# Expert FFN blocks: sharing the low-half subtraction of the hidden rows between VectorE and GpSimd, and a new schedule for splitting the expert weights

A Trainium2 kernel in raw Bass, reviewed for correctness before it was run.

## The reference

~~~python
import numpy as np
import jax
import jax.numpy as jnp
def _softmax(x, axis=-1):
    return jax.nn.softmax(x, axis=axis)
def _gelu(x):
    return jax.nn.gelu(x, approximate=True)
def _silu(x):
    return jax.nn.silu(x)
def _sigmoid(x):
    return jax.nn.sigmoid(x)
def _layernorm(x, axis=-1, eps=1e-05):
    m = jnp.mean(x, axis=axis, keepdims=True)
    v = jnp.var(x, axis=axis, keepdims=True)
    return (x - m) / jnp.sqrt(v + eps)
def _scatter_add(tgt, idx, src, axis=0):
    return tgt.at[idx].add(src)
def _segment_sum(src, seg, n):
    return jax.ops.segment_sum(src, seg, n)
kernel_name = 'mk_xattn_ffn_d2_seqx_r4_5a370c'
def setup_inputs(seed: int=0):
    np.random.seed(seed)
    _w = jnp.asarray
    def _rec_inputs():
        import jax
        import jax.numpy as jnp
        _rk = jax.random.key(seed)
        x = -0.0003929 + 0.9999 * jax.random.normal(jax.random.fold_in(_rk, 1), (32, 128, 256), jnp.float32)
        _lenS = 128 - jax.random.randint(jax.random.fold_in(_rk, 7), (32,), 0, max(1, 128 // 4) + 1, jnp.int32)
        _lenS2 = 128 - jax.random.randint(jax.random.fold_in(_rk, 8), (32,), 0, max(1, 128 // 4) + 1, jnp.int32)
        _ctx_1024P = jax.random.normal(jax.random.fold_in(_rk, 11), (32, 16, 256), jnp.float32)
        _ctx_1024c = jax.random.dirichlet(jax.random.fold_in(_rk, 511), 0.3 * jnp.ones((16,), jnp.float32), (32, 128))
        _ctx_1024t = jnp.einsum('bsk,bkd->bsd', _ctx_1024c, _ctx_1024P)
        _ctx_1024t = _ctx_1024t * jax.lax.rsqrt(jnp.mean(jnp.square(_ctx_1024t)) + 1e-12) * 0.953939
        ctx_1024 = 2.81802e-05 + 1.00001 * (_ctx_1024t + 0.3 * jax.random.normal(jax.random.fold_in(_rk, 611), (32, 128, 256), jnp.float32))
        _validS = jnp.arange(128)[None, :] < _lenS[:, None]
        _validS2 = jnp.arange(128)[None, :] < _lenS2[:, None]
        _causal = jnp.tril(jnp.ones((128, 128), dtype=bool))
        mask_BxS_bk1 = jnp.broadcast_to(_validS[:, :], (32, 128))
        return (x, ctx_1024, mask_BxS_bk1)
    x, ctx_1024, mask_BxS_bk1 = _rec_inputs()
    def _L0_xattn_setup():
        import jax, jax.numpy as jnp
        import numpy as np
        B, L, D = (4, 1024, 256)
        key = jax.random.key(seed)
        k1, k2 = jax.random.split(key)
        Q = jax.random.normal(k1, (B, L, D), dtype=jnp.float32)
        K = jax.random.normal(k2, (B, L, D), dtype=jnp.float32)
        return {'Q': Q, 'K': K}
    _L0_xattn_all = _L0_xattn_setup()
    _L0_xattn_in = {k: v for k, v in _L0_xattn_all.items() if k in ()}
    del _L0_xattn_all
    def _L0_ffn_setup():
        import jax, jax.numpy as jnp
        import numpy as np
        TOP_K = 2
        key = jax.random.key(seed)
        k1, k2, k3, k4 = jax.random.split(key, 4)
        B, T, D, H, E = (2, 512, 256, 512, 8)
        x = jax.random.normal(k1, (B, T, D), dtype=jnp.float32)
        w12 = jax.random.normal(k2, (E, 2 * H, D), dtype=jnp.float32) * D ** (-0.5)
        w3 = jax.random.normal(k3, (E, D, H), dtype=jnp.float32) * H ** (-0.5)
        gate_w = jax.random.normal(k4, (E, D), dtype=jnp.float32) * D ** (-0.5)
        return {'x': x, 'w12': w12, 'w3': w3, 'gate_w': gate_w}
    _L0_ffn_all = _L0_ffn_setup()
    _L0_ffn_in = {k: v for k, v in _L0_ffn_all.items() if k in ('w12', 'w3', 'gate_w')}
    del _L0_ffn_all
    def _L1_xattn_setup():
        import jax, jax.numpy as jnp
        import numpy as np
        B, S, D = (16, 512, 256)
        NEG_BIG = 1000000000.0
        key0 = jax.random.key(seed)
        kq, kk, kv, km = jax.random.split(key0, 4)
        query = jax.random.normal(kq, (B, S, D), dtype=jnp.float32)
        key = jax.random.normal(kk, (B, S, D), dtype=jnp.float32)
        value = jax.random.normal(kv, (B, S, D), dtype=jnp.float32)
        mask = jax.random.randint(km, (B, S), 0, 2).astype(jnp.bool_)
        return {'query': query, 'key': key, 'value': value, 'mask': mask}
    _L1_xattn_all = _L1_xattn_setup()
    _L1_xattn_in = {k: v for k, v in _L1_xattn_all.items() if k in ()}
    del _L1_xattn_all
    def _L1_ffn_setup():
        import jax, jax.numpy as jnp
        import numpy as np
        EPS = 1e-05
        def rmsnorm(x):
            var = jnp.mean(jnp.square(x), axis=-1, keepdims=True)
            return x * jax.lax.rsqrt(var + 1e-06)
        def activation_quant(x):
            scale = 127.0 / jnp.clip(jnp.max(jnp.abs(x), axis=-1, keepdims=True), EPS, None)
            return jnp.clip(jnp.round(x * scale), -128, 127) / scale
        def weight_quant(w):
            scale = 1.0 / jnp.clip(jnp.mean(jnp.abs(w)), EPS, None)
            return jnp.clip(jnp.round(w * scale), -1, 1) / scale
        def bitlinear(x, w, b):
            xn = rmsnorm(x)
            xq = xn + jax.lax.stop_gradient(activation_quant(xn) - xn)
            wq = w + jax.lax.stop_gradient(weight_quant(w) - w)
            return jnp.einsum('bsi,oi->bso', xq, wq) + b
        key = jax.random.key(seed)
        k1, k2, k3 = jax.random.split(key, 3)
        B, S, D, H = (4, 512, 256, 1024)
        x = jax.random.normal(k1, (B, S, D), dtype=jnp.float32)
        w1 = jax.random.normal(k2, (H, D), dtype=jnp.float32) * D ** (-0.5)
        b1 = jnp.zeros((H,), dtype=jnp.float32)
        w2 = jax.random.normal(k3, (D, H), dtype=jnp.float32) * H ** (-0.5)
        b2 = jnp.zeros((D,), dtype=jnp.float32)
        return {'x': x, 'w1': w1, 'b1': b1, 'w2': w2, 'b2': b2}
    _L1_ffn_all = _L1_ffn_setup()
    _L1_ffn_in = {k: v for k, v in _L1_ffn_all.items() if k in ('w1', 'b1', 'w2', 'b2')}
    del _L1_ffn_all
    return {'x': x, 'ctx_1024': ctx_1024, 'mask_BxS_bk1': mask_BxS_bk1, 'L0_ffn_w12': _L0_ffn_in['w12'], 'L0_ffn_w3': _L0_ffn_in['w3'], 'L0_ffn_gate_w': _L0_ffn_in['gate_w'], 'L1_ffn_w1': _L1_ffn_in['w1'], 'L1_ffn_b1': _L1_ffn_in['b1'], 'L1_ffn_w2': _L1_ffn_in['w2'], 'L1_ffn_b2': _L1_ffn_in['b2']}
def reference(x, ctx_1024, mask_BxS_bk1, L0_ffn_w12, L0_ffn_w3, L0_ffn_gate_w, L1_ffn_w1, L1_ffn_b1, L1_ffn_w2, L1_ffn_b2):
    import jax
    import jax.numpy as jnp
    def _L0_xattn_ref(Q, K):
        import jax, jax.numpy as jnp
        import numpy as np
        B, L, D = (4, 1024, 256)
        scores = jnp.einsum('btd,bsd->bts', K, K)
        Lq = Q.shape[1]
        mask = jnp.tril(jnp.ones((Lq, Lq), dtype=scores.dtype))
        scores = scores * mask[None, :, :]
        Q_proj = jnp.einsum('bts,bsd->btd', scores, Q)
        return Q + Q_proj
    def _L0_ffn_ref(x, w12, w3, gate_w):
        import jax, jax.numpy as jnp
        import numpy as np
        TOP_K = 2
        E = gate_w.shape[0]
        H = w3.shape[-1]
        scores = jnp.einsum('btd,ed->bte', x, gate_w)
        topk_scores, topk_idx = jax.lax.top_k(scores, TOP_K)
        topk_probs = jax.nn.softmax(topk_scores, axis=-1)
        total_probs = jnp.sum(jax.nn.one_hot(topk_idx, E, dtype=topk_probs.dtype) * topk_probs[..., None], axis=-2)
        h12 = jnp.einsum('btd,ehd->bteh', x, w12)
        h1, h2 = (h12[..., :H], h12[..., H:])
        hidden = jax.nn.silu(h1) * h2
        expert_out = jnp.einsum('bteh,edh->bted', hidden, w3)
        y = jnp.sum(total_probs[..., None] * expert_out, axis=-2)
        return y
    def _L1_xattn_ref(query, key, value, mask):
        import jax, jax.numpy as jnp
        import numpy as np
        B, S, D = (16, 512, 256)
        NEG_BIG = 1000000000.0
        d = query.shape[-1]
        scale = 1.0 / jnp.sqrt(jnp.asarray(d, dtype=query.dtype))
        e = jnp.einsum('bid,bjd->bij', query, key) * scale
        m = mask.astype(query.dtype)[:, :, None]
        e = e - (1.0 - m) * NEG_BIG
        a = jax.nn.softmax(e, axis=-1)
        return jnp.einsum('bij,bjd->bid', a, value)
    def _L1_ffn_ref(x, w1, b1, w2, b2):
        import jax, jax.numpy as jnp
        import numpy as np
        EPS = 1e-05
        def rmsnorm(x):
            var = jnp.mean(jnp.square(x), axis=-1, keepdims=True)
            return x * jax.lax.rsqrt(var + 1e-06)
        def activation_quant(x):
            scale = 127.0 / jnp.clip(jnp.max(jnp.abs(x), axis=-1, keepdims=True), EPS, None)
            return jnp.clip(jnp.round(x * scale), -128, 127) / scale
        def weight_quant(w):
            scale = 1.0 / jnp.clip(jnp.mean(jnp.abs(w)), EPS, None)
            return jnp.clip(jnp.round(w * scale), -1, 1) / scale
        def bitlinear(x, w, b):
            xn = rmsnorm(x)
            xq = xn + jax.lax.stop_gradient(activation_quant(xn) - xn)
            wq = w + jax.lax.stop_gradient(weight_quant(w) - w)
            return jnp.einsum('bsi,oi->bso', xq, wq) + b
        h = bitlinear(x, w1, b1)
        h = jax.nn.gelu(h, approximate=False)
        return bitlinear(h, w2, b2)
    x = x + _L0_xattn_ref(_layernorm(x, axis=-1), ctx_1024)
    x = x + _L0_ffn_ref(_layernorm(x, axis=-1), L0_ffn_w12, L0_ffn_w3, L0_ffn_gate_w)
    x = x + _L1_xattn_ref(_layernorm(x, axis=-1), ctx_1024, ctx_1024, mask_BxS_bk1)
    x = x + _L1_ffn_ref(_layernorm(x, axis=-1), L1_ffn_w1, L1_ffn_b1, L1_ffn_w2, L1_ffn_b2)
    return x
_drawn_inputs = setup_inputs
def setup_inputs(seed=0):
    import zlib
    import numpy as np
    out = dict(_drawn_inputs(seed))
    spreads = {'L1_ffn_b1': (0.0, 2.0), 'L1_ffn_b2': (0.0, 2.0)}
    factors = {'L0_ffn_w12': 8.0,
     'L0_ffn_w3': 8.0,
     'L0_ffn_gate_w': 8.0,
     'L1_ffn_w1': 64.0,
     'L1_ffn_w2': 64.0}
    for name, (base, spread) in spreads.items():
        noise = np.random.default_rng([zlib.crc32(name.encode()), seed]).standard_normal(out[name].shape)
        drawn = base * np.exp(spread * noise) if base else spread * noise
        out[name] = jnp.asarray(drawn.astype(out[name].dtype))
    for name, factor in factors.items():
        out[name] = (out[name] * factor).astype(out[name].dtype)
    return out
~~~

## The kernel before

This version passed the check below.

Parts that the change does not touch are left out, as marked.

~~~python
from contextlib import ExitStack
from functools import partial
from itertools import islice
import concourse.bass as bass
from concourse import mybir
ALU = mybir.AluOpType
ACT = mybir.ActivationFunctionType
DT = mybir.dt
F32, F32R, F16, BF16 = DT.float32, DT.float32r, DT.float16, DT.bfloat16
I32, U32, U8 = DT.int32, DT.uint32, DT.uint8
AX_X = mybir.AxisListType.X
P = 128
T = 32
D = 256
DC = D // P
E = 8
H = 512
HC = H // P
F = 1024
FC = F // P
Q = 4
NQ = T // Q
R = 2 * Q
NR = T // R
NB = 2 * T + E - 1
REGION = T * P + P
SPARE = E * REGION
Z_ROWS = SPARE + (E - 1) * P
ZP = 14
HANDED = 8
ZW = 2 * D + 8
PAD = NB * P
TOKENS = PAD + 2 * T * P
SOON = 20
NB1 = 32
EARLY = 16
KEPT = 48
ROWS_AT, SUMS_AT, NORMS_AT = (56, 58, 63, 67), 54, 64
WEIGH = 8
ZB = 4
READ = 8
LN_EPS = 1e-5
RMS_EPS = 1e-6
QUANT_EPS = 1e-5
NEG_BIG = 1e9
Z_SCALE = 1024.0
ROUND = 1.5 * 2.0 ** 23
LOW_MID = 0x4600
ROUND_LOW = ROUND + LOW_MID
LOW_STEP = 256.0
LOW_OFFSET = 6.0
RSQRT_SEED = 0x5F3759DF
HUGE = 3e38
def after(eng, sem, count):
    if not (isinstance(count, int) and count <= 0):
        eng.wait_ge(sem, count)
def apart(eng, sem, count):
    if isinstance(count, int):
        after(eng, sem, count)
    else:
        eng.wait_ge(sem, count)
        eng.nop(nofuse=True)
class Chain:
    def __init__(self, eng, sem, start):
        self.eng, self.sem, self.start, self.n = eng, sem, start, 0
    def post(self, ins):
        ins.then_inc(self.sem, 1)
        self.n += 1
    def join(self):
        self.eng.wait_ge(self.sem, self.start + self.n)
    def link(self, ins):
        self.post(ins)
# ... lines 73 to 106 left out
VARIANCE_N = 8
RSQRT_N = 11
# ... lines 109 to 113 left out
def build(nc, x, turned, c_rows, c_turned, mask, w12, w3, gate, w1, b1, w2, b2, out):
    z_rows = nc.dram_tensor("z_rows", (Z_ROWS, ZW // 2), I32, kind="Internal").ap()
    token_rows = nc.dram_tensor("rows_of_tokens", (TOKENS, D), F32, kind="Internal").ap()
    b1_rows = nc.dram_tensor("b1_part_rows", (2, F), F32, kind="Internal").ap()
    whole = ExitStack()
    with whole:
        def sbw(name, shape, dt):
            return whole.enter_context(nc.sbuf_tensor(name, shape, dt))
        def sem(name):
            return whole.enter_context(nc.semaphore(name))
        PS = whole.enter_context(nc.psum_tensor("banks", [P, 8, 512], F32))
# ... lines 125 to 131 left out
        def sbm(name, shape, dt):
            return moe.enter_context(nc.sbuf_tensor(name, shape, dt))
# ... lines 134 to 144 left out
        with nc.Block() as block:
# ... lines 146 to 162 left out
            def _(dve):
                first_layer[4](dve)
                second_layer[4](dve)
def raw_of(W, at):
    flat = W.rearrange("p s a c h -> p s (a c h)").bitcast(F32)
    return flat[:, at, :].rearrange("p s n -> p (s n)")
def part_of(W, at, part):
    return W[:, at, part, :, :].rearrange("p s c h -> p (s c h)")
def layer0(nc, beside, sem, sbm, PS, X1, ident, ident16, rowmask, zp, W12, W3, blk_slot, blk_row,
           blk_scale, z_rows, token_rows, xd, turned, gate, mask, w12, w3):
# ... lines 173 to 184 left out
    rows = []
    def block_values(eng, table, j, most):
        _, found = nc.values_load_multi_w_load_instructions(
            table[0:1, j:min(j + READ, NB)], engines=(eng,), min_val=0, max_val=most,
            skip_runtime_bounds_check_because="sums of counts that are at most the number of rows or experts")
        return found
    st = ExitStack()
    with st:
        def sb(name, shape, dt=F32):
            return st.enter_context(nc.sbuf_tensor(name, shape, dt))
# ... lines 195 to 197 left out
        g = sb("hidden_T", [P, H])
        gh = sb("hidden_T_high", [P, 2, H], F16)
        gl = sb("hidden_T_low", [P, 2, H], F16)
        cT = win[:, :, :, :, :].rearrange("p u a c h -> p (u a c h)").bitcast(F32).rearrange("p (t d) -> p t d", t=2 * Q)
        junk = zturn[:, :, :, :].rearrange("p z c t -> p (z c t)").bitcast(BF16).rearrange("p (n d) -> p n d", n=2)
# ... lines 203 to 228 left out
        order = sb("slots_by_rank", [P, 2 * E], I32)
        late_work = work[:, 2 * D + 2 * E:2 * D + 2 * E + 4 * (T - SOON) * E].rearrange("p (k t e) -> p k t e", k=4, e=E)
        y = work[:, 0:Q * (D + E)].rearrange("p (u d) -> p u d", u=Q)
        z = work[:, Q * (D + E):Q * (D + E) + 2 * D].rearrange("p (u d) -> p u d", u=2)
# ... lines 233 to 242 left out
        LG = sb("logits", [P, T, E])
# ... lines 244 to 253 left out
        w_in = [sem(f"w_of_expert_in{e}") for e in range(E)]
        gm_in = sem("gate_and_mask_in")
        ones_made, made, set_up = sem("ones_made"), sem("constants_made"), sem("set_up")
        x_stat, y_made, norms_made = sem("x_stat"), sem("y_made"), sem("norms_made")
        sc_made, sm_made, qp_made, x1_made, x1_stat = (sem(n) for n in (
            "scores_made", "scores_masked", "qproj_made", "x1_made", "x1_stat"))
        z_made, zh_made, zl_made, lg_made = (sem(n) for n in (
            "z_made", "z_high_made", "z_low_made", "logits_made"))
        g_summed, xg_made, xg_kept, yg_made, gap_made = (sem(n) for n in (
            "gate_summed", "x_by_gate_made", "x_by_gate_kept", "y_by_gate_made", "gaps_scaled"))
        picked, ranked, put, tables = sem("picked"), sem("ranked"), sem("places_put"), sem("block_tables")
        spread_made = sem("block_values_spread")
        scattered = [sem(f"z_scattered{k}") for k in range(ZP)]
        tails = sem("tails_zeroed")
        exped, told_put = sem("gap_exped"), sem("told_put")
        squared, totalled, scaled = sem("moe_w_squared"), sem("moe_w_totalled"), sem("moe_w_scaled")
        w_high, w_low = sem("w12_and_w3_high"), sem("w_low")
        z_in = [sem(f"z_turned{n}") for n in range(ZB)]
        h1_made, h2_made, s_made, g_made = (sem("moe_" + n) for n in ("h1", "h2", "silu", "hidden"))
        win_made = sem("moe_w12_of_block")
        gh_made, gl_made, yo_made, ye_made = (sem("moe_" + n) for n in ("hidden_high", "hidden_low", "y", "ye"))
        told_got, weighed = sem("told_got"), sem("rows_weighed")
        handed = [sem(f"rows_handed{k}") for k in range(HANDED)]
        all_handed = sem("all_rows_handed")
        SCALE = 13
        FIRST_LINKS, SECOND_LINKS = 17, 19
        SET_UP = 9
        NORM, LATE_NORM = 17, VARIANCE_N + RSQRT_N + 3
        PICK, PUT = 13, 7
        MADE = 18
        ORDERED, SPREAD1, TABLE1 = 16, 25, 29
        SPREAD2, TABLE2 = TABLE1 + 28, TABLE1 + 32
        TAILS = 16 * (E + 2)
        batches = ((0, 4, None, None), (4, 8, None, None), (8, 14, 0, 4), (14, 20, 4, 8), (20, 26, 8, 14),
                   (26, 32, 14, 20), (32, 32, 20, 32))
        batch_step = {1: 1, 2: 6, 3: 10, 4: 16, 5: 22}
        spans, col_x, col_z, batch_x, batch_z = [], {}, {}, {}, {}
        n = 0
        for b, (x0, x1, z0, z1) in enumerate(batches):
            lo = n
            for t in range(x0, x1):
                col_x[t], batch_x[t], n = n, b, n + 1
            for t in range(z0 or 0, z1 or 0):
                col_z[t], batch_z[t], n = n, b, n + 1
            spans.append((lo, n))
        x_stat_step = {0: (4, 8), 2: (8, 9), 3: (9, 11), 4: (11, 12), 5: (12, 14), 6: (14, 16), 7: (16, 17), 8: (17, 18),
                       9: (18, 20), 10: (20, 21), 11: (21, 22), 12: (22, 23), 13: (23, 24), 14: (24, 26)}
        x_stat_step.update({t - 11: (t, t + 1) for t in range(26, T)})
        z_step = {t: t + 7 if t < 8 else t + 9 for t in range(SOON)}
        z_tiles = {s0: [t for t in z_step if z_step[t] == s0] for s0 in range(T + 1)}
        late_z = {t - 10: t for t in range(SOON, T)}
        ROUTES = ((0, 4), (4, 8), (8, 14), (14, 20), (20, 32))
        route_end = [t1 for t0, t1 in ROUTES]
        LAST = len(ROUTES) - 1
        SOON_ROUTES = route_end.index(SOON) + 1
        pieces = []
        for t0, t1 in ROUTES:
            cuts = [t0] + [t for t in range(t0 + 1, t1) if t % ZP == 0] + [t1]
            pieces.append(list(zip(cuts[:-1], cuts[1:])))
        pieces_done = [sum(len(p) for p in pieces[:r + 1]) for r in range(len(ROUTES))]
        route_of = {t: r for r, (t0, t1) in enumerate(ROUTES) for t in range(t0, t1)}
        SPARE_BANK = 5
        UP_BANKS = (1, 2, 3, 4, 0)
        rank_bank = [7] * LAST + [SPARE_BANK]
        w12_step = {0: 0, 3: 1, 5: 2, 8: 3, 10: 4, 12: 5, 14: 6, 16: 7}
        w3_step = {2: 0, 4: 1, 7: 2, 9: 3, 11: 4, 13: 5, 15: 6, 17: 7}
        x_step = {1: 4, 4: 5, 7: 6, 10: 7}
        w12_square = {5: 0, 8: 1, 11: 2, 14: 3, 16: 4, 18: 5, 21: 6, 23: 7}
        w3_square = {6: 0, 9: 1, 12: 2, 15: 3, 17: 4, 19: 5, 22: 6, 24: 7}
        TOTAL_STEP = 25
        TABLE_STEP = 27
        LOWS = ((0, 0, 768), (0, 768, 1536), (0, 1536, 2048), (1, 0, 256), (1, 256, 1024))
        NLOW = len(LOWS)
        HIGHS = ((0, 0, 1024), (0, 1024, 2048), (1, 0, 1024))
        high_step = {28: (0, 0), 29: (0, 1), 31: (1, 0)}
        low_step = {29: ((0, 0),), 30: ((0, 1), (0, 2))}
        high_at = {4 * k - 7 + n: (k, n) for k in range(2, E) for n in range(3)}
        low_at = {0: ((1, 2),), 1: ((1, 3), (1, 4))}
        for k in range(2, E):
            low_at.update({4 * k - 6: ((k, 0),), 4 * k - 5: ((k, 1),), 4 * k - 4: ((k, 2), (k, 3)), 4 * k - 3: ((k, 4),)})
        RANK_AT, EXP_AT, PUT_AT, TABLE_AT, SPREAD_AT = 8, 9, 10, 13, 22
        MOVED = [32 * len(range(k, T, ZP)) for k in range(ZP)]
        def moved(j):
            return 16 * (j // HANDED) + 16
        def kept_at(j):
            return j % T if j < KEPT else EARLY + j % (T - EARLY)
        def kept_before(j):
            return j - T if j < KEPT + T - EARLY else j - (T - EARLY)
        def up_bank(j, half):
            return PS[:, UP_BANKS[(2 * j + half) % len(UP_BANKS)], :]
        def z_of(t):
            return z[:, t % 2, :] if t < SOON else late_z3[:, t % 3, :]
        def normed(b):
            return NORM * (b + 1) if b < len(batches) - 1 else NORM * b + LATE_NORM
        def x_row(t):
            return X1[:, t, :]
        def raw(kind, at):
            return raw_of((W12, W3)[kind], at)
        def part(kind, at, which):
            return part_of((W12, W3)[kind], at, which)
        def slots_by_rank(eng):
            _, found = nc.values_load_multi_w_load_instructions(
                order[0:1, :], engines=(eng,), min_val=0, max_val=E,
                skip_runtime_bounds_check_because="numbers of experts, or of the slot beside theirs")
            return [bass.ds(n, 1) for n in found[E:]], [bass.ds(n, 1) for n in found[0:E]]
        def sync(sp):
# ... lines 360 to 402 left out
            for k in range(ZP):
                sp.wait_ge(scattered[k], 32 * len(range(k, SOON, ZP)))
            for j in range(ZB):
                load(j)
# ... lines 407 to 411 left out
            for j in range(ZB, NB):
# ... lines 413 to 417 left out
                if j == NB1 - 2 * ZB:
                    sp.wait_ge(tables, TABLE1 + 1)
                    _, tail = nc.values_load_multi_w_load_instructions(
                        tail_row[0:1, :], engines=(mybir.EngineType.SP,), min_val=0, max_val=SPARE - P,
                        skip_runtime_bounds_check_because="a region's first row and its count of rows, at most the number of rows")
                    for e in range(E):
                        sp.dma_start(z_rows[bass.ds(tail[e], P), :], zeros).then_inc(tails, 16)
# ... lines 425 to 435 left out
                if j % READ == 0:
                    after(sp, weighed, WEIGH * (j // READ))
                    for n in range(j, min(j + READ, NB)):
                        load_told(n)
        def gpsimd(pool):
# ... lines 441 to 478 left out
            def hand_out(j):
                pool.wait_ge(weighed, WEIGH * (j // READ + 1))
                pool.wait_ge(ye_made, j + 1)
                after(pool, handed[j % HANDED], moved(j - HANDED) if j >= HANDED else 0)
                pool.indirect_dma_start(token_rows[:, :], bass.IndirectOffsetOnAxis(ap=dest[:, j:j + 1], axis=0),
                                        X1[:, kept_at(j), :], None, compute_op=ALU.add).then_inc(handed[j % HANDED], 16)
            def late_norms():
                b = len(batches) - 1
                lo, hi = spans[b]
                pool.wait_ge(norms_made, NORM * b)
                pool.wait_ge(x1_stat, batches[b][3])
                ch = Chain(pool, norms_made, NORM * b)
                m, gap, vr, r, u = (a[:, lo:hi] for a in (msum, mdif, var, rst, tmp))
                for _ in variance(pool, ch, stt[:, lo:hi, :], m, gap, vr, 1.0, LN_EPS):
                    pass
                for _ in rsqrt_small(pool, ch, r, vr, u, gap):
                    pass
                ch.post(pool.tensor_scalar(m, m, -1.0, None, ALU.mult))
                ch.link(pool.tensor_tensor(nsc[:, lo:hi], r, unit[:, lo:hi], ALU.mult))
                ch.post(pool.tensor_tensor(nbi[:, lo:hi], m, nsc[:, lo:hi], ALU.mult))
                assert ch.n == LATE_NORM, ch.n
            def low_late_z(t):
                pool.wait_ge(zl_made, t)
                pool.wait_ge(zh_made, t + 1)
                pool.tensor_tensor(zp[:, t % ZP, D // 2:D].bitcast(F16), z_of(t), zp[:, t % ZP, 0:D // 2].bitcast(F16), ALU.subtract)\
                    .then_inc(zl_made, 1)
            for t in range(SOON):
                scatter(t)
            late_norms()
            low_late_z(SOON)
            for t in range(SOON, T):
                if t + 1 < T:
                    low_late_z(t + 1)
                scatter(t)
            for k in range(ZP):
                pool.wait_ge(scattered[k], MOVED[k])
            pool.sem_inc(tails, 16)
            for g0 in range(NQ):
                pool.wait_ge(rows_in[g0], 32)
            pool.wait_ge(zeroed, 16 * NQ)
            for j in range(NB):
                hand_out(j)
                if j == NORMS_AT:
                    beside["norms"](pool)
            for j in range(NB - HANDED, NB):
                pool.wait_ge(handed[j % HANDED], moved(j))
            pool.sem_inc(all_handed, 1)
        def scalar(act):
            a = nc.scalar
            def square(e, n, count):
                after(act, squared, count - 1)
                act.wait_ge(w_in[e], 32)
                at = slice(e, e + 1)
                a.activation(junk[:, count % 2, :], raw(0, at)[:, n * 2 * H:(n + 1) * 2 * H] if n < 2 else raw(1, at), ACT.Square, accum_out=ss[:, 3 * e + n:3 * e + n + 1]).then_inc(squared, 1)
            def high_w(k, kind):
                after(act, w_low, NLOW * k - (3, 0)[kind] if k else 0)
                a.activation(part(kind, to[k], 0), raw(kind, own_slot[k]), ACT.Copy,
                             scale=by_rank[:, 7 + kind, k:k + 1]).then_inc(w_high, 1)
# ... lines 537 to 547 left out
            def make_z(t):
                after(act, zl_made, t - 1 if t < SOON else t - 2)
                act.wait_ge(norms_made, normed(batch_z[t]))
                c = col_z[t]
# ... lines 552 to 566 left out
            def round_g(j, u):
                after(act, yo_made, j - 1)
                act.wait_ge(g_made, j + 1)
                a.activation(gh[:, u, :], g[:, :], ACT.Copy).then_inc(gh_made, 1)
            def keep_y(j, u):
                if j < T:
                    act.wait_ge(rows_in[j // Q], 32)
                else:
                    n = kept_before(j)
                    act.wait_ge(handed[n % HANDED], moved(n))
                act.wait_ge(weighed, WEIGH * (j // READ + 1))
                act.wait_ge(yo_made, j + 1)
                a.activation(X1[:, kept_at(j), :], PS[:, 6 + u, 0:D], ACT.Copy, scale=weight[:, j:j + 1]).then_inc(ye_made, 1)
            count = 0
# ... lines 581 to 605 left out
            for j in range(NB):
# ... lines 607 to 619 left out
                if j == 0:
                    high_w(1, 1)
                if j in high_at:
                    high_part(*high_at[j])
            beside["q"](act)
            keep_y(NB - 1, (NB - 1) % 2)
        def tensor(pe):
# ... lines 627 to 668 left out
            def spread_out(again):
                n = NB - NB1 if again else NB1
                pe.wait_ge(tables, SPREAD2 if again else SPREAD1)
                pe.matmul(PS[:, SPARE_BANK if again else 6, 0:6 * n], ones[0:n, :], spread_of(again)[0:n, :, :].rearrange("p c j -> p (c j)"),
                          start=True, stop=True).then_inc(spread_made, 1)
            def may_go_up(j):
                if j < NB:
                    pe.wait_ge(win_made, j + 1)
                    after(pe, s_made, j - 1)
                    after(pe, g_made, j - 2)
                    pe.wait_ge(z_in[j % ZB], 16 * (j // ZB) + 16)
            def up(j, u):
                for half, done in ((0, h1_made), (1, h2_made)):
                    if j == 0 and half == 1:
                        pe.wait_ge(x1_made, T - 1)
                        pe.wait_ge(lg_made, T - 1)
                    for hc in range(HC):
                        at = half * H + hc * P
                        n = 0
                        for c in range(DC):
                            for zpart, wp in ((0, 0), (1, 0), (0, 1)):
                                k = zpart * DC + c
                                mm = pe.matmul(up_bank(j, half)[:, hc * P:(hc + 1) * P],
                                               win[:, u, wp, c, at:at + P], zturn[:, j % ZB, k, :],
                                               start=(n == 0), stop=(n == 3 * DC - 1))
                                n += 1
                    mm.then_inc(done, 1)
            def down(j, u, e):
                pe.wait_ge(gl_made, j + 1)
                after(pe, ye_made, j - 1)
                n = 0
                for c in range(HC):
                    for gg, wp in ((gh, 1), (gh, 0), (gl, 0)):
                        mm = pe.matmul(PS[:, 6 + u, 0:D], gg[:, u, c * P:(c + 1) * P],
                                       W3[:, e, wp, c, :].rearrange("p a d -> p (a d)"),
                                       start=(n == 0), stop=(n == 3 * HC - 1))
                        n += 1
                        if n == 3 * HC - 2:
                            may_go_up(j + 3)
                mm.then_inc(yo_made, 1)
            pe.wait_ge(made, MADE)
            pe.wait_ge(gm_in, 32)
            for c in range(DC):
                mm = pe.matmul(PS[:, 7, 0:E], ones[:, :], gT[:, c, :], start=(c == 0), stop=(c == DC - 1))
            mm.then_inc(g_summed, 1)
            pe.wait_ge(set_up, SET_UP)
            for s0 in range(T + 1):
                if s0 - 3 in route_end:
                    rank(route_end.index(s0 - 3))
                if s0 < T:
# ... lines 719 to 752 left out
        def spread_of(again):
            n = NB - NB1 if again else NB1
            home = work[:, 2 * E * T:] if again else s[:, E * T:]
            return home[:, 0:6 * n].rearrange("p (c j) -> p c j", c=6)
        def vector(dve):
# ... lines 758 to 792 left out
            def norms(b):
# ... lines 794 to 802 left out
                ch.post(v.tensor_tensor(m, s_in[:, :, 1], s_in[:, :, 4], ALU.add))
                ch.post(v.tensor_tensor(gap, s_in[:, :, 1], s_in[:, :, 4], ALU.subtract))
                ch.post(v.tensor_tensor(vr, s_in[:, :, 2], s_in[:, :, 5], ALU.add))
                yield
# ... lines 807 to 884 left out
            def low_w(k, n):
# ... lines 886 to 888 left out
                else:
                    dve.wait_ge(w_high, 4 + 3 * (k - 2) + (1 if n == 0 else 2 + kind))
                after(dve, w_low, NLOW * k - (3, 2, 2, 0, 0)[n] if k else 0)
                v.scalar_tensor_tensor(out=part(kind, to[k], 1)[:, c0:c1], in0=raw(kind, own_slot[k])[:, c0:c1],
                                       scalar=by_rank[:, 7 + kind, k:k + 1], in1=part(kind, to[k], 0)[:, c0:c1],
                                       op0=ALU.mult, op1=ALU.subtract).then_inc(w_low, 1)
            def route_work(r):
                if r == LAST:
# ... lines 897 to 966 left out
            def tell_tails():
                dve.wait_ge(put, PUT * len(ROUTES))
                v.tensor_copy(tail_row[:, :], next_row[:, len(ROUTES) % 2, :]).then_inc(tables, 1)
            def block_tables():
                n = NB1
# ... lines 972 to 1024 left out
                ch.join()
                ch.post(v.tensor_tensor(lead[:, 0:E], blocks, bend, ALU.subtract))
                ch.post(v.tensor_tensor(hot[:, 0:E], own_j[:, 0:1].broadcast_to([P, E]), bend, ALU.is_ge))
                ch.post(v.tensor_scalar(lead[:, E:E + 1], bend[:, E - 1:E], -1.0, None, ALU.mult))
# ... lines 1029 to 1032 left out
                ch.join()
                ch.post(v.tensor_scalar(taken, lead[:, 0:E], float(NB1), 0.0, ALU.add, ALU.max))
                ch.post(v.tensor_reduce(found, hot[:, 0:E], AX_X, ALU.add))
                yield
# ... lines 1037 to 1039 left out
                ch.post(v.tensor_tensor(hot, exp_e[:, 0:E + 1], found.broadcast_to([P, E + 1]), ALU.is_equal))
                ch.post(v.tensor_tensor(taken, taken, blocks, ALU.min))
                yield
                ch.join()
# ... lines 1044 to 1066 left out
            def late_tables():
                n = NB - NB1
                K = 2 * E
# ... lines 1070 to 1082 left out
                ch = Chain(dve, tables, TABLE1 + 1)
                dve.wait_ge(put, PUT * len(ROUTES))
                ch.post(v.tensor_tensor(counts, next_row[:, :, :], exp_base[:, 0:E].unsqueeze(1).broadcast_to([P, 2, E]),
                                        ALU.subtract))
                yield
                for k in range(2):
# ... lines 1089 to 1103 left out
                ch.join()
                ch.post(v.tensor_tensor(halves(length), ends_of[:, 1:3, :], ends_of[:, 0:2, :], ALU.subtract))
                yield
                ch.join()
# ... lines 1108 to 1110 left out
                ch.post(v.tensor_tensor(hot[:, 0:K], own_j[:, 0:1].broadcast_to([P, K]), bend, ALU.is_ge))
                ch.post(v.tensor_tensor(lead[:, 0:K], length, bend, ALU.subtract))
                ch.post(v.tensor_scalar(lead[:, K:K + 1], bend[:, K - 1:K], -1.0, None, ALU.mult))
                ch.post(v.tensor_scalar(by_rank[:, 0, :], by_rank[:, 2, :], float(REGION), None, ALU.mult))
# ... lines 1115 to 1136 left out
                ch.post(v.scalar_tensor_tensor(out=own[:, 0:1], in0=led, scalar=float(P), in1=own[:, 0:1],
                                               op0=ALU.mult, op1=ALU.add))
                yield
                ch.join()
                ch.post(v.tensor_tensor(spread[0:n, :, :], ident[0:n, 0:n].unsqueeze(1).broadcast_to([n, 6, n]),
                                        own[0:n, :].unsqueeze(2).broadcast_to([n, 6, n]), ALU.mult))
                assert TABLE1 + 1 + ch.n == SPREAD2, ch.n
                yield
                dve.wait_ge(spread_made, 2)
                keep_tables(ch, PS[:, SPARE_BANK, 0:6 * n], slice(NB1, NB))
                assert TABLE1 + 1 + ch.n == TABLE2, ch.n
            def hold(j, u):
                if j % READ == 0 and j:
                    if j == NB1:
                        dve.wait_ge(tables, TABLE2)
                    e[:] = block_values(mybir.EngineType.DVE, blk_slot, j, E)
                dve.wait_ge(w_low, NLOW * min(E, (j - 1) // 4 + 1) if j >= 2 else 3)
                after(dve, h2_made, j - 1)
                v.tensor_copy(win[:, u, :, :, :].rearrange("p a c h -> p (a c h)"),
                              W12[:, bass.ds(e[j % READ], 1), :, :, :].rearrange("p b a c h -> p (b a c h)")).then_inc(win_made, 1)
            def hidden(j, u):
                after(dve, gl_made, j)
                dve.wait_ge(s_made, j + 1)
                dve.wait_ge(h2_made, j + 1)
                v.scalar_tensor_tensor(out=g[:, :], in0=up_bank(j, 1), scalar=blk_scale[:, 1, j:j + 1],
                                       in1=s[:, :], op0=ALU.mult, op1=ALU.mult).then_inc(g_made, 1)
            def rest_g(j, u):
                after(dve, yo_made, j - 1)
                dve.wait_ge(gh_made, j + 1)
                if j == 0:
                    dve.wait_ge(w_low, NLOW)
                v.tensor_tensor(gl[:, u, :], g[:, :], gh[:, u, :], ALU.subtract).then_inc(gl_made, 1)
            def weigh(b):
                cols = slice(READ * b, min(READ * b + READ, NB))
                n = cols.stop - cols.start
                ch = Chain(dve, weighed, WEIGH * b)
                dve.wait_ge(told_got, 16 * cols.stop)
                ch.post(v.tensor_tensor(hit[:, 0:n], told_in[:, cols, 1], blk_code[:, cols], ALU.is_equal))
                ch.link(v.tensor_scalar(share[:, 0:n], told_in[:, cols, 2], 1.0, None, ALU.add))
                ch.post(v.scalar_tensor_tensor(out=aim[:, 0:n], in0=hit[:, 0:n], scalar=-float(T * P),
                                               in1=told_in[:, cols, 0], op0=ALU.mult, op1=ALU.add))
                ch.post(v.reciprocal(share[:, 0:n], share[:, 0:n]))
                ch.link(v.tensor_tensor(hit[:, 0:n], hit[:, 0:n], told_in[:, cols, 2], ALU.max))
                ch.post(v.tensor_tensor(dest[:, cols], aim[:, 0:n], spill[:, cols], ALU.max))
                ch.link(v.tensor_tensor(share[:, 0:n], share[:, 0:n], blk_scale[:, 2, cols], ALU.mult))
                ch.link(v.tensor_tensor(weight[:, cols], hit[:, 0:n], share[:, 0:n], ALU.mult))
# ... lines 1183 to 1185 left out
            for b, (x0, x1, z0, z1) in enumerate(batches):
                if z1:
                    v.memset(unit[:, col_z[z0]:col_z[z1 - 1] + 1], (0.375 if z1 < T else 1.0) * Z_SCALE).then_inc(set_up, 1)
            dve.wait_ge(gm_in, 32)
            dve.wait_ge(g_summed, 1)
            v.tensor_scalar(gmean[:, :], PS[:, 7, 0:E], 1.0 / (D * Z_SCALE), None, ALU.mult).then_inc(set_up, 1)
            dve.wait_ge(set_up, SET_UP - 2)
            v.scalar_tensor_tensor(out=gT[:, :, :], in0=gT[:, :, :], scalar=1.0 / Z_SCALE,
                                   in1=gmean[:, :].unsqueeze(1).broadcast_to([P, DC, E]), op0=ALU.mult,
                                   op1=ALU.subtract).then_inc(set_up, 1)
            v.tensor_scalar(rowmask[:, :], mf[:, :], -NEG_BIG, NEG_BIG, ALU.mult, ALU.add).then_inc(set_up, 1)
            dve.wait_ge(set_up, SET_UP)
# ... lines 1198 to 1208 left out
            for s0 in range(T + 1):
                b = [b for b in batch_step if batch_step[b] == s0]
                norm_links = norms(b[0]) if b else iter(())
                if s0 - 1 in route_end:
                    choice_links = choose(route_end.index(s0 - 1))
# ... lines 1214 to 1243 left out
                if 2 <= s0:
                    x1_moments(s0 - 2)
                if s0 == min(low_step):
                    dve.wait_ge(tables, ORDERED)
                    own_slot, to = slots_by_rank(mybir.EngineType.DVE)
# ... lines 1249 to 1274 left out
            hold(2, 0)
            rest_g(0, 0)
            for j in range(NB):
                u = j % 2
# ... lines 1279 to 1283 left out
                if j == TABLE_AT:
                    advance(put_links, PUT)
                    put_told(LAST)
                    tell_tails()
                    table = late_tables()
                    table_links = islice(table, SECOND_LINKS)
                if j == SPREAD_AT:
                    advance(table_links, SECOND_LINKS)
                if j == SPREAD_AT + 2:
                    advance(table, 1)
                if j + 3 < NB:
                    hold(j + 3, 1 - u)
                    if j < SPREAD_AT:
                        more(j)
                if j + 1 < NB:
                    hidden(j + 1, 1 - u)
                    if j < SPREAD_AT:
                        more(j)
                for piece in low_at.get(j, ()):
                    low_w(*piece)
                if j + 1 < NB:
                    rest_g(j + 1, 1 - u)
                    if j < SPREAD_AT:
                        more(j)
                if j == 0:
                    weigh(0)
                if (j + 2) % READ == 0 and j + 2 < NB:
                    weigh((j + 2) // READ)
                if SUMS_AT <= j < SUMS_AT + EARLY:
                    beside["sum"](dve, j - SUMS_AT)
    return sync, gpsimd, scalar, tensor, vector, all_handed, rows_in, w_in, [32] * R, work, win_made, ye_made
RB = 2 * R
def layer1(nc, beside, sem, PS, X1, ident, ident16, rowmask, zp, token_rows, cd, ctd, b1, b1_rows, b2, w1, w2, od, steps_done, x_in, c_in, c_before, late_tile, held, handed_on):
    W_PARTS, MAGIC = 4, 4
    quarters = [(n, q) for n in range(2) for q in range(W_PARTS)]
    size_at = {16 + m: quarters[2 * m:2 * m + 2] for m in range(W_PARTS)}
    round_at = {21 + m: quarters[2 * m:2 * m + 2] for m in range(W_PARTS)}
    sign_at = {22 + m: [nq] for m, nq in enumerate(quarters)}
    st = ExitStack()
    with st:
        def sb(name, shape, dt=F32):
            return st.enter_context(nc.sbuf_tensor(name, shape, dt))
        w1q = sb("w1_ternary", [P, DC, F], F16)
# ... lines 1327 to 1369 left out
        LINKS = VARIANCE_N + RSQRT_N + 3
        NORM_N = VARIANCE_N + RSQRT_N
        def normed(b):
            return LINKS * (b + 1)
        NORMS = ((0, R), (R, EARLY), (EARLY, EARLY + Q), (EARLY + Q, EARLY + R), (EARLY + R, T))
# ... lines 1375 to 1402 left out
        RS = 12
        HB = tuple((t, t + Q) for t in range(0, T - Q, Q)) + ((T - Q, T - Q // 2), (T - Q // 2, T))
        h_batch = [[t0 <= t < t1 for t0, t1 in HB].index(True) for t in range(T)]
        h_ended = {t1: n for n, (t0, t1) in enumerate(HB)}
        NORMED = tuple((t, t + R) for t in range(0, T, R))
        L1, L2 = 7, 4
        LATE = 9
        SIZE_AT, HEAD = 22, 3
        XT, BT, YS, SC = 7, 6, (5, 0), (2, 6)
        def low_half(a):
            return a.bitcast(F16).rearrange("p (d two) -> p d two", two=2)[:, :, 0]
        def at(i, k):
            return bass.ds(R * i + k, 1)
        def x_row(i, k):
            return X1[:, at(i, k), :].rearrange("p a d -> p (a d)")
        by_token = token_rows[PAD:, :].rearrange("(n p t) d -> p n t d", n=2, p=P)
        def second_rows(t):
            g = t // Q
            return early_rows[g % 2][:, t % Q, :] if t < EARLY else rows[:, t - EARLY, :]
        def load_own(sp, g):
            sp.dma_start(X1[:, Q * g:Q * g + Q, :], by_token[:, 0, Q * g:Q * g + Q, :]).then_inc(x_in[g], 16)
        def load_second(sp, g):
            home = early_rows[g % 2] if Q * g < EARLY else rows[:, Q * g - EARLY:Q * g - EARLY + Q, :]
            if Q * g < EARLY:
                after(sp, x2_own, Q * (g - 1))
# ... lines 1428 to 1472 left out
        if True:
# ... lines 1474 to 1774 left out
            def vector(dve):
# ... lines 1776 to 1790 left out
                def moments_x3(i, k):
                    apart(dve, x3_made, R * i + (k + 1))
                    v.bn_stats(st3[:, at(i, k), :].rearrange("p a s -> p (a s)"), x_row(i, k)).then_inc(x3_stat, 1)
                def group(i):
                    for k in range(R):
# ... lines 1796 to 1833 left out
                def b1_parts():
                    dve.wait_ge(b1_moved, 16)
                    v.tensor_copy(bhl[:, 0, :], b1c[:, :]).then_inc(b3_made, 1)
                    dve.wait_ge(b3_made, 1)
                    v.tensor_tensor(bhl[:, 1, :], b1c[:, :], bhl[:, 0, :].bitcast(F32), ALU.subtract).then_inc(b3_made, 1)
                def mean_of(n):
                    dve.wait_ge(w_total, n + 1)
# ... lines 1841 to 1956 left out
def kernel(x, ctx_1024, mask_BxS_bk1, L0_ffn_w12, L0_ffn_w3, L0_ffn_gate_w, L1_ffn_w1, L1_ffn_b1, L1_ffn_w2, L1_ffn_b2):
# ... lines 1958 to 1978 left out
    for name, a in laid.items():
        a = np.ascontiguousarray(a)
        arrays[f"in_{name}"] = a
        args.append(nc.dram_tensor(f"in_{name}", a.shape, mybir.dt.from_np(a.dtype), kind="ExternalInput").ap())
    out = nc.dram_tensor("out", (P, T, D), F32, kind="ExternalOutput").ap()
# ... lines 1984 to 1987 left out
~~~

## The change

In the routed expert layer each block splits its hidden rows `g` into an fp16 high part `gh` and an fp16 remainder `gl`. The change moves the remainder's subtraction for blocks 4 to 13 (`POOL_LOW`) from VectorE to GpSimd, which would otherwise sit waiting for the late token tiles, and counts those blocks on a new semaphore `gl_pool`. A helper `low_rows` picks the right semaphore and count for the two consumers. The VectorE time saved goes to splitting the experts' weights earlier, at the steps listed in `LOW_AT`.

~~~diff
--- before.py
+++ after.py
@@ -271,8 +271,9 @@
         z_in = [sem(f"z_turned{n}") for n in range(ZB)]
         h1_made, h2_made, s_made, g_made = (sem("moe_" + n) for n in ("h1", "h2", "silu", "hidden"))
         win_made = sem("moe_w12_of_block")
         gh_made, gl_made, yo_made, ye_made = (sem("moe_" + n) for n in ("hidden_high", "hidden_low", "y", "ye"))
+        gl_pool = sem("moe_hidden_low_by_pool")
         told_got, weighed = sem("told_got"), sem("rows_weighed")
         handed = [sem(f"rows_handed{k}") for k in range(HANDED)]
         all_handed = sem("all_rows_handed")
         SCALE = 13
@@ -321,17 +322,28 @@
         w12_square = {5: 0, 8: 1, 11: 2, 14: 3, 16: 4, 18: 5, 21: 6, 23: 7}
         w3_square = {6: 0, 9: 1, 12: 2, 15: 3, 17: 4, 19: 5, 22: 6, 24: 7}
         TOTAL_STEP = 25
         TABLE_STEP = 27
+        POOL_LOW = range(4, 14)
         LOWS = ((0, 0, 768), (0, 768, 1536), (0, 1536, 2048), (1, 0, 256), (1, 256, 1024))
         NLOW = len(LOWS)
         HIGHS = ((0, 0, 1024), (0, 1024, 2048), (1, 0, 1024))
         high_step = {28: (0, 0), 29: (0, 1), 31: (1, 0)}
         low_step = {29: ((0, 0),), 30: ((0, 1), (0, 2))}
-        high_at = {4 * k - 7 + n: (k, n) for k in range(2, E) for n in range(3)}
+        LOW_AT = (2, 5, 8, 11, 15, 19)
+        high_at = {LOW_AT[k - 2] - 1 + n: (k, n) for k in range(2, E) for n in range(3)}
         low_at = {0: ((1, 2),), 1: ((1, 3), (1, 4))}
         for k in range(2, E):
-            low_at.update({4 * k - 6: ((k, 0),), 4 * k - 5: ((k, 1),), 4 * k - 4: ((k, 2), (k, 3)), 4 * k - 3: ((k, 4),)})
+            at = LOW_AT[k - 2]
+            if k < 6:
+                low_at.update({at: ((k, 0),), at + 1: ((k, 1), (k, 2)), at + 2: ((k, 3), (k, 4))})
+            else:
+                low_at.update({at: ((k, 0),), at + 1: ((k, 1),), at + 2: ((k, 2), (k, 3)), at + 3: ((k, 4),)})
+        def low_rows(eng, j):
+            if j in POOL_LOW:
+                eng.wait_ge(gl_pool, j - POOL_LOW[0] + 1)
+            else:
+                after(eng, gl_made, j + 1 - min(max(j - POOL_LOW[0], 0), len(POOL_LOW)))
         RANK_AT, EXP_AT, PUT_AT, TABLE_AT, SPREAD_AT = 8, 9, 10, 13, 22
         MOVED = [32 * len(range(k, T, ZP)) for k in range(ZP)]
         def moved(j):
             return 16 * (j // HANDED) + 16
@@ -496,17 +508,24 @@
                 ch.post(pool.tensor_scalar(m, m, -1.0, None, ALU.mult))
                 ch.link(pool.tensor_tensor(nsc[:, lo:hi], r, unit[:, lo:hi], ALU.mult))
                 ch.post(pool.tensor_tensor(nbi[:, lo:hi], m, nsc[:, lo:hi], ALU.mult))
                 assert ch.n == LATE_NORM, ch.n
+            def rest_g(j):
+                after(pool, yo_made, j - 1)
+                pool.wait_ge(gh_made, j + 1)
+                pool.tensor_tensor(gl[:, j % 2, :], g[:, :], gh[:, j % 2, :], ALU.subtract).then_inc(gl_pool, 1)
             def low_late_z(t):
                 pool.wait_ge(zl_made, t)
                 pool.wait_ge(zh_made, t + 1)
                 pool.tensor_tensor(zp[:, t % ZP, D // 2:D].bitcast(F16), z_of(t), zp[:, t % ZP, 0:D // 2].bitcast(F16), ALU.subtract)\
                     .then_inc(zl_made, 1)
             for t in range(SOON):
                 scatter(t)
             late_norms()
-            low_late_z(SOON)
+            for j in POOL_LOW:
+                rest_g(j)
+                if j == 11:
+                    low_late_z(SOON)
             for t in range(SOON, T):
                 if t + 1 < T:
                     low_late_z(t + 1)
                 scatter(t)
@@ -693,9 +712,9 @@
                                                start=(n == 0), stop=(n == 3 * DC - 1))
                                 n += 1
                     mm.then_inc(done, 1)
             def down(j, u, e):
-                pe.wait_ge(gl_made, j + 1)
+                low_rows(pe, j)
                 after(pe, ye_made, j - 1)
                 n = 0
                 for c in range(HC):
                     for gg, wp in ((gh, 1), (gh, 0), (gl, 0)):
@@ -1154,9 +1173,10 @@
                 after(dve, h2_made, j - 1)
                 v.tensor_copy(win[:, u, :, :, :].rearrange("p a c h -> p (a c h)"),
                               W12[:, bass.ds(e[j % READ], 1), :, :, :].rearrange("p b a c h -> p (b a c h)")).then_inc(win_made, 1)
             def hidden(j, u):
-                after(dve, gl_made, j)
+                if j:
+                    low_rows(dve, j - 1)
                 dve.wait_ge(s_made, j + 1)
                 dve.wait_ge(h2_made, j + 1)
                 v.scalar_tensor_tensor(out=g[:, :], in0=up_bank(j, 1), scalar=blk_scale[:, 1, j:j + 1],
                                        in1=s[:, :], op0=ALU.mult, op1=ALU.mult).then_inc(g_made, 1)
@@ -1301,9 +1321,10 @@
                         more(j)
                 for piece in low_at.get(j, ()):
                     low_w(*piece)
                 if j + 1 < NB:
-                    rest_g(j + 1, 1 - u)
+                    if j + 1 not in POOL_LOW:
+                        rest_g(j + 1, 1 - u)
                     if j < SPREAD_AT:
                         more(j)
                 if j == 0:
                     weigh(0)
~~~

## The check

The check is the build for the chip, then a run in the instruction-level simulator with its race detector on. The run must end, and the outputs must be finite and agree with the reference within bounds. The ways it can end:

A. it passes
B. a data race: two accesses to the same memory (SBUF, PSUM or DRAM) that nothing orders, a PSUM bank conflict among them
C. a semaphore race: a wait that different increments can meet, or an increment or clear that is not ordered with a wait and can change what the wait sees
D. deadlock or hang: instructions wait on each other for ever, whether the build finds the cycle, the simulator stops, or the run times out
E. NaN or inf turns up in an output or on the way
F. wrong values: finite, but they differ from the reference by more than the check allows
G. a read of memory that was never written or still holds another tile's data, or an access out of bounds
H. the build refuses the kernel: no space, an operand or instruction that the hardware rules do not allow, or a check of the builder such as low-precision accumulation
I. the chip stops the program with an error

## The review, before the run

**Counts of `gl_made` and `gl_pool`.** VectorE now runs `rest_g` for blocks 0..3 and 14 onward; GpSimd runs blocks 4..13.
- For j=3, `low_rows` asks for `gl_made` 4.
- For j=4 it asks for `gl_pool` 1, and for j=13 for `gl_pool` 10.
- For j=14 it asks for `gl_made` 15 − 10 = 5, which is the fifth VectorE increment.
- Each semaphore has one producer, and both visible waits on the old count (`down` and `hidden`) were converted.

**`g` (single buffer).** `hidden(j)` overwrites it after `low_rows(dve, j - 1)`. GpSimd's `rest_g(j)` first waits `gh_made` j+1. That wait covers ACT's read of `g` and, through `g_made`, VectorE's write. So both readers are ordered before the overwrite.

**`gl[u]` and `gh[u]`.** `after(pool, yo_made, j - 1)` means `down(j-2)` has finished with the slot. At the hand-overs (blocks 4, 5 and 14, 15) the previous writer is another engine. It is ordered through `down(j-2)`, which waited for that writer's semaphore. `round_g` on ACT reuses `gh` after `yo_made`, so after the earlier subtraction too.

**W3 visibility to PE.** Losing VectorE's program order before `gl_made` could have exposed W3's low half. For j ≥ 4, however, `up(j)` waits `win_made` j+1. `hold(j)` has by then waited `w_low` for every expert that block can need. Block 0's special wait stays on VectorE.

**GpSimd order and deadlock (least trust).** GpSimd runs scatters 0..19, `late_norms`, `rest_g` 4..11, `low_late_z(20)`, `rest_g` 12 and 13, then the old sequence.
- The early scatters finish before any block is loaded, since sync waits on `scattered` for them.
- `late_norms` needs `x1_stat` 32, which belongs to the attention loop and its tail.
- `low_late_z(20)` needs `zh_made` 21, from ACT's `make_z(20)` at block step 10. `rest_g(12)` sits behind it, so ACT must finish that high half before `round_g(13)`, about step 12. It does.
- `make_z(23)` at step 13 needs `zl_made` 21, which is `low_late_z(20)`. `make_z(24)` at step 14 needs `low_late_z(21)`, right after `rest_g(13)`.
- `scatter(20)` needs the last route's places, told by VectorE at step 13. Of the new count, that step needs only `gl_pool` 9 on entry and 10 for `hidden(14)`, both ahead of the scatter. No cycle appears. Part of ACT's loop is hidden, so this rests on its visible offsets.

**Weight schedule.** High parts run at ACT steps 1–3, 4–6, 7–9, 10–12, 14–16 and 18–20. Low parts run at VectorE steps 2–4, 5–7, 8–10, 11–13, 15–18 and 19–22. No dictionary key collides.
- Pieces 1 and 2, at `at + 1` or later, need the second high part, made at ACT step `at`. Pieces 3 and 4 need the third, made at `at + 1`.
- `hold(4k+1)` runs at step 4k−2, which is 6, 10, 14, 18, 22 and 26. The low parts end at 4, 7, 10, 13, 18 and 22, all in time.
- `high_part(k, 2)` overwrites the previous expert's raw W3 and needs `low_w(k-1, 4)`. For k=3 that is ACT step 6 against VectorE step 4. For k=7 it is 20 against 18.
- The order of `w_low` increments is unchanged, so its counts still name the same pieces. The target slot holds only raw data already consumed, so blocks in flight do not read it.

**Operands and numerics.** The GpSimd subtraction touches SBUF only, which respects the Trainium skill's "PSUM — Partial Sum Buffer" page. The fp32-minus-fp16-to-fp16 form follows `low_late_z`. Values match the old ones. `j % 2` equals the `1 - u` that was passed for block j+1. One more semaphore is unlikely to exhaust the 256 on the core, of which some are reserved.

**Residual doubts.** A hidden wait on `gl_made`, or a hidden rebinding of `g` inside `gpsimd`, would break this. The loop variable `g0` suggests the name was kept free.

Chances: A 86%, B 4%, C 1%, D 5%, E 0.5%, F 1.5%, G 0.5%, H 1%, I 0.5%.
Forecast: A.

## The result

The version passed the check.

## An earlier try

An earlier version of this change produced NaN or inf:

~~~text
NonfiniteError: w3_slots has 510 nan elements, 1.556396484375%
~~~

From that version to this one:

~~~diff
--- before.py
+++ after.py
@@ -324,25 +324,24 @@
         TOTAL_STEP = 25
         TABLE_STEP = 27
         POOL_LOW = range(4, 14)
         LOWS = ((0, 0, 768), (0, 768, 1536), (0, 1536, 2048), (1, 0, 256), (1, 256, 1024))
         NLOW = len(LOWS)
         HIGHS = ((0, 0, 1024), (0, 1024, 2048), (1, 0, 1024))
         high_step = {28: (0, 0), 29: (0, 1), 31: (1, 0)}
         low_step = {29: ((0, 0),), 30: ((0, 1), (0, 2))}
         LOW_AT = (2, 5, 8, 11, 15, 19)
-        high_at = {LOW_AT[k - 2] - 1 + n - (1 if k > 2 else 0): (k, n) for k in range(2, E) for n in range(3)}
+        high_at = {LOW_AT[k - 2] - 1 + n: (k, n) for k in range(2, E) for n in range(3)}
         low_at = {0: ((1, 2),), 1: ((1, 3), (1, 4))}
         for k in range(2, E):
             at = LOW_AT[k - 2]
             if k < 6:
-                low_at.update({at: ((k, 0), (k, 1)) if k > 2 else ((k, 0),), at + 1: ((k, 2),) if k > 2 else ((k, 1),),
-                               at + 2: ((k, 3), (k, 4)) if k > 2 else ((k, 2), (k, 3), (k, 4))})
+                low_at.update({at: ((k, 0),), at + 1: ((k, 1), (k, 2)), at + 2: ((k, 3), (k, 4))})
             else:
                 low_at.update({at: ((k, 0),), at + 1: ((k, 1),), at + 2: ((k, 2), (k, 3)), at + 3: ((k, 4),)})
         def low_rows(eng, j):
             if j in POOL_LOW:
                 eng.wait_ge(gl_pool, j - POOL_LOW[0] + 1)
             else:
                 after(eng, gl_made, j + 1 - min(max(j - POOL_LOW[0], 0), len(POOL_LOW)))
         RANK_AT, EXP_AT, PUT_AT, TABLE_AT, SPREAD_AT = 8, 9, 10, 13, 22
         MOVED = [32 * len(range(k, T, ZP)) for k in range(ZP)]
~~~

## Which parts matter

Each of these was run through the same check:

- the change without its part at lines 697 to 697 (from `pe.wait_ge(gl_made, j + 1)`) of the kernel before: deadlocked ("DeadlockException: Deadlock detected! / simulate(): machine quiescent with 5 timeline(s) still parked — deadlock: /   core 0 I-1712: parked on SemWait { wait: SyncWait { sync_type: semaphore, id: 180, ant_name: Some("moe_y"), wait_mode: sem_ge_imm, wait_value: Some(5), wait_reg: None }, receive_overhead_ns: 8 }")

## Why

**The weight schedule, which an earlier try got wrong.** `high_at` is a dictionary keyed by block step, so two entries with one key leave only the later one.
- With `LOW_AT = (2, 5, 8, 11, 15, 19)` and the line `high_at = {LOW_AT[k - 2] - 1 + n: (k, n) ...}`, the keys are 1–3, 4–6, 7–9, 10–12, 14–16 and 18–20. They number eighteen, all distinct.
- The earlier try subtracted one more for k > 2. Then k = 2 still had 1–3 while k = 3 had 3–5. Key 3 was built as (2, 2) and then replaced by (3, 0), so the W3 high part of rank 2 was never made.

No wait noticed the loss at that point. `low_w(2, 3)` waits for `w_high` at `4 + 3 * (k - 2) + 2 + kind`, which is 7. The leading 4 matches the three entries of `high_step` plus `high_w(1, 1)`. In the earlier try (2, 0) and (2, 1) gave 5 and 6, and (3, 0), a W12 piece, gave 7. The count was met by a different piece of work.

The error text fits this. 510 NaN at 1.556396484375% means 32768 elements, which is 128 partitions × 256 columns. `LOWS[3]` is `(1, 0, 256)`, the first W3 piece.

The share fits as well. In fp32 words read as fp16, the low halves are almost random, and about 1 in 32 is a NaN; the high halves are ordinary. That predicts about 512 of 32768. So the slot very likely still held raw fp32 weights. Unwritten memory would have been NaN throughout. A [P, 256] read of W3 in `down` has the same size, but a block of rank 2 goes up only after its low parts are counted, so VectorE's read comes first.

By the formula, the last wait (k = 7) asks for 22, and the earlier try would have reached 21. A hang would therefore have followed had the NaN not stopped it (not run).

**The consumers of the split count.** `gl_made` gets four increments from blocks 0–3; its fifth comes from `rest_g(14)`. With the old line `pe.wait_ge(gl_made, j + 1)` kept, the run deadlocked.
- In PE order, `down(4)` waits for `gl_made` 5 before its own `yo_made` increment.
- In VectorE order, `rest_g(14)` comes after `hidden(14)`, which waits for `h2_made` 15.
- `up(14)` gives that count. PE checks its readiness inside `down(11)`, which comes after `down(4)`.

So `down(4)` waits for something behind itself. The reported wait on "moe_y" for 5 is a follower, since only `down(4)` raises that count from 4 to 5. Both GpSimd's `rest_g(6)` and ACT's `keep_y(4)` or `round_g(6)` wait for 5, and the message does not say which was parked.

`low_rows` repairs this with `gl_pool` 1–10 for blocks 4–13 and `gl_made` 5 for block 14. `hidden` needs the same change, because its old wait for `gl_made` j would stop at j = 5 (not run).

**The single buffer `g`.** `low_rows(dve, j - 1)` in `hidden` holds VectorE until GpSimd has read `g`. GpSimd's `pool.wait_ge(gh_made, j + 1)` covers both the write of `g` and ACT's read. Without the first wait, the overwrite would race with GpSimd (not run).

**The two slots of `gl`.** `after(pool, yo_made, j - 1)` keeps block j from overwriting what `down(j - 2)` still reads. At block 14 the last writer of the slot was GpSimd, and `down(12)` had waited for it.

**GpSimd's order.** `low_late_z(SOON)` stands after `rest_g(11)`. `make_z(20)` is at step 10, before the `round_g(13)` that depends on `rest_g(12)`, so by the visible offsets ACT reaches it first.

**Not settled.** No run shows whether another place for `low_late_z` would hang. `high_part` and part of ACT's loop are left out, so the waits of `high_part` are inferred from `high_w`, and ACT's order from the visible offsets.

## On a chip

The pass says nothing of speed. By the Trainium skill's "SBUF — State Buffer" page, a VectorE instruction with two SBUF inputs contends with a GpSimd instruction that reads SBUF, and the later one waits, so the moved subtraction may hold up VectorE work. How much of the intended gain remains on a chip is shown by nothing here.

## The review in hindsight

The forecast was right. Two steps decided it. One was the list of steps ending "No dictionary key collides", which is exactly where the earlier try failed. The other was the count of `gl_made` and `gl_pool` around blocks 3, 4, 13 and 14, with "both visible waits on the old count (`down` and `hidden`) were converted"; leaving the first of these unconverted deadlocked.

One gap is real. The review checked the `w_low` counts ("its counts still name the same pieces") but compared the high parts by step only. VectorE waits for `w_high` by number, in `4 + 3 * (k - 2) + ...`, and the earlier try shows that number being met by another expert's piece. The order of `high_at` against that formula needed its own line. It holds here, because the eighteen keys rise in the order (k, n).

The doubt about a hidden wait on `gl_made` was fair, and the pass shows that none broke this run.

## What to carry to other kernels

When a schedule is a dictionary built by a formula over steps, write out all keys and compare their number with the number of work items, because a duplicate key drops work in silence. A wait on a running count does not name the piece it needs: after a lost or reordered producer, another increment can satisfy it and old bytes can be read. When one producer's count is split between two engines, convert every consumer and check the number at both hand-overs; one wait left on the old count was enough to deadlock here.
